# A change to a kernel

A Trainium2 kernel in raw Bass. Each change is traced through the code before it is run; then its result is given, and at the end why.

## The inputs

From the reference program:

~~~python
kernel_name = 'mk_seq_postln_d1_jaxref_r4_80aa3b'
~~~

The reference program's inputs, by name, type and shape:

~~~text
L0_attn_x: float32 [8, 512, 256]
L0_attn_ln1_w: float32 [256]
L0_attn_ln1_b: float32 [256]
L0_attn_Wqk: float32 [64, 256]
L0_attn_bqk: float32 [64]
L0_attn_Wv: float32 [512, 256]
L0_attn_bv: float32 [512]
L0_attn_Wg: float32 [512, 256]
L0_attn_bg: float32 [512]
L0_attn_Wo: float32 [256, 512]
L0_attn_bo: float32 [256]
L0_attn_ln2_w: float32 [256]
L0_attn_ln2_b: float32 [256]
L0_attn_gamma: float32 [4, 64]
L0_attn_beta: float32 [4, 64]
L0_attn_pos_emb: float32 [65]
L0_ffn_Wfc_s: float32 [256, 1024]
L0_ffn_bfc_s: float32 [1024]
L0_ffn_Wproj_s: float32 [1024, 256]
L0_ffn_bproj_s: float32 [256]
L0_ffn_Wr: float32 [256, 8]
L0_ffn_Wfc: float32 [8, 256, 1024]
L0_ffn_bfc: float32 [8, 1024]
L0_ffn_Wproj: float32 [8, 1024, 256]
L0_ffn_bproj: float32 [8, 256]
~~~

## The kernel

This version passes the check below. Parts that the changes do not touch are left out, as marked.

~~~python
from contextlib import ExitStack
import numpy as np
import concourse.bass as bass
from concourse import mybir
F32 = mybir.dt.float32
F32R = mybir.dt.float32r
BF16 = mybir.dt.bfloat16
I32 = mybir.dt.int32
U32 = mybir.dt.uint32
ALU = mybir.AluOpType
ACT = mybir.ActivationFunctionType
AX = mybir.AxisListType.X
P = 128
B, T, D = 8, 512, 256
N = B * T
QK = 64
E = 512
G = 64
MAX_REL = 32
HID = 1024
NE = 8
KD = D // P
KE = E // P
KH = HID // P
TT = T // P
NT = N // P
S = 512
ST = S // P
HS = S // 2
HT = HS // P
SHARED = N // S
FIRST = SHARED - 3
BIG, SMALL, ONES = 12, 8, 7
ROUTED = BIG + SMALL
COLS = BIG * ST + SMALL * HT + ONES
assert BIG % 2 == 0 and SMALL % 2 == 0 and COLS == (2 * N - NE) // P + NE
BLOCKS = ROUTED + ONES
ROW = D + 2
EPS = 1e-5
LO = 32
BR = LO + 1
RSQRT_SEED = float(0x5F3759DF)
BQK, GQ, GK, BQ, BK, L1W, L1B, BG = 0, 2, 4, 6, 8, 10, 12, 14
NVEC = 18
def is_int(n):
    return isinstance(n, int)
def size(r, small):
    return HT if (r >= BIG if is_int(r) else small) else ST
def tiles(r, small):
    if r >= BIG if is_int(r) else small:
        return BIG * (ST - HT) + r * HT
    return r * ST
def tile_of_one(o):
    return BIG * ST + SMALL * HT + o
def need(engine, sem, n):
    if not is_int(n) or n > 0:
        engine.wait_ge(sem, n)
class Links:
    def __init__(self, engine, sem):
        self.engine, self.sem, self.base, self.k, self.loop = engine, sem, 0, 0, None
    def __call__(self, instruction):
        self.k += 1
        instruction.then_inc(self.sem, 1)
        self.engine.wait_ge(self.sem, self.base + self.k)
    def total(self):
        return self.base + self.k
    def at(self, base):
        self.base, self.k = base, 0
    def enter(self, step, first, per_step):
        if not self.loop:
            self.loop = (self.total(), per_step)
        self.at(self.loop[0] + (step - first) * per_step)
    def leave(self):
        assert self.k == self.loop[1], (self.k, self.loop)
    def end(self, steps):
        self.at(self.loop[0] + steps * self.loop[1])
        self.loop = None
def rsqrt(nc, link, y, half, v, tmp):
    link(nc.vector.tensor_single_scalar(half, v.bitcast(I32), 1, ALU.logical_shift_right))
    link(nc.vector.tensor_scalar(y.bitcast(I32), half, -1.0, RSQRT_SEED, ALU.mult, ALU.add))
    for _ in range(3):
        link(nc.vector.tensor_tensor(tmp, y, y, ALU.mult))
        link(nc.vector.scalar_tensor_tensor(tmp, tmp, -0.5, v, ALU.mult, ALU.mult))
        link(nc.vector.scalar_tensor_tensor(y, tmp, 1.5, y, ALU.add, ALU.mult))
def root_refined(nc, link, y, root, v, tmp):
    link(nc.vector.reciprocal(y, root))
    link(nc.vector.tensor_tensor(tmp, y, y, ALU.mult))
    link(nc.vector.scalar_tensor_tensor(tmp, tmp, -0.5, v, ALU.mult, ALU.mult))
    link(nc.vector.scalar_tensor_tensor(y, tmp, 1.5, y, ALU.add, ALU.mult))
# ... lines 90 to 102 left out
def build(nc, a, out):
    ctx = ExitStack()
    def sem(name):
        return ctx.enter_context(nc.semaphore(name))
    XHL = nc.dram_tensor("x1_parts", (B, P, 2 * KD * T), F32, kind="Internal").ap()
    X1D = nc.dram_tensor("x1_rows", (N, ROW), F32, kind="Internal").ap()
    RES = nc.dram_tensor("residual_sums", (N + S, D), F32, kind="Internal").ap()
    BOTH = nc.dram_tensor("output_biases", (NE, D), F32, kind="Internal").ap()
    with ctx:
        keep = lambda n, s, t: ctx.enter_context(nc.sbuf_tensor("k_" + n, s, t))
# ... lines 113 to 116 left out
        SHW = 1 - FIRST % 2
# ... lines 118 to 125 left out
        bank = [ctx.enter_context(nc.psum_tensor(f"bank{i}", [P, 512], F32)) for i in range(8)]
        attention(nc, a, locals())
        experts(nc, a, out, locals())
def attention(nc, a, shared):
# ... lines 130 to 135 left out
    with ExitStack() as ctx:
        sb = lambda n, s, t=F32: ctx.enter_context(nc.sbuf_tensor("s_" + n, s, t))
        sem = lambda n: ctx.enter_context(nc.semaphore(n))
# ... lines 139 to 148 left out
        WR = P - 32
# ... lines 150 to 209 left out
        CONSTS = 5
        def stages(b):
            is_main, ahead = (not is_int(b) or b < B), (not is_int(b) or b < B - 1)
            return is_main, ahead, not is_int(b) or 1 <= b <= B, not is_int(b) or 2 <= b <= B + 1
        SETS, ROWS = (6, B + 2), 32
        def steps(engine, step, last_in_loop=B - 1, end=B + 2):
            for b in range(3):
                step(b)
            with engine.Fori(3, last_in_loop) as b:
                step(b)
            for b in range(last_in_loop, end):
                step(b)
        def rows_of(c):
            lo = c % (P // ROWS) * ROWS
            return slice(lo, lo + 2 * NE)
        def bidx(ap, b):
            return ap[bass.ds(b, 1)].rearrange("b p t d -> (b p) t d")
# ... lines 227 to 232 left out
            def load(done, *pairs):
                for dst, src in pairs:
                    sp.dma_start(dst, src).then_inc(done, 16)
# ... lines 236 to 250 left out
            def first_parts(n):
                done, dst = (((g_mm, 4 * B), (xTh[:, :, :], xTl[:, :, :])), ((o_mm, 2 * B), (uh[:, 0:KD, :], uh[:, KD:, :])))[n]
                sp.wait_ge(*done)
                sp.wait_ge(sh_st, 32 * (B - 2))
                for q in range(2):
                    sp.dma_start(dst[q].bitcast(F32), XHL[n].rearrange("p (q k n) -> q p k n", q=2, k=KD)[q]).then_inc(ld_xT[n], 16)
# ... lines 257 to 268 left out
                def queries_moved():
                    sp.wait_ge(lql_rd, b + 1)
                    sp.dma_start(lq[0:QK, :].bitcast(F32), qkr[QK:P, 1, :]).then_inc(lq_rd, 16)
# ... lines 272 to 321 left out
            def weights_hi(n):
                act.wait_ge(ld_w[n], 16)
                copy(weights[n][0][:], raws[n]).then_inc(wh_rd, 1)
            def x_transposed(b, chunks=range(KD)):
                for c in chunks:
                    act.wait_ge(xT_mm, 2 * b + c + 1)
                    nc.scalar.activation(xT[:, c, :], bank[(7, 0)[c]][:, :], ACT.Identity, scale=vec[:, L1W + c:L1W + c + 1],
                                         bias=vec[:, L1B + c:L1B + c + 1]).then_inc(xT_ev, 1)
                for c in chunks:
                    act.wait_ge(xT_ev, 1 if is_int(b) and b == 0 else 2 * b + c)
                    copy(xTh[:, c, :], xT[:, c, :]).then_inc(xTh_rd, 1)
            def normed(o, i, k, done, tiles=range(TT)):
                for t in tiles:
                    last = nc.scalar.activation(o[:, t, :], i[:, t, :], ACT.Identity, scale=rs[:, k + t:k + t + 1],
                                                bias=shift[:, k + t:k + t + 1])
                last.then_inc(done, 1)
            def expert_chunk(j):
                act.wait_ge(fc_mm, j + 1)
                need(act, hl_rd, j - 1)
                nc.scalar.activation(e_h[j % 2], bank[j % 2][:, :], ACT.Gelu_apprx_tanh, bias=bfc[SHW][:, j:j + 1]).then_inc(h_ev, 1)
                act.wait_ge(h_ev, j + 1)
                need(act, pj_mm, j - 3)
                copy(e_hh[j % 4], e_h[j % 2]).then_inc(hh_rd, 1)
            def beside(*chunks):
                for j in chunks:
                    expert_chunk(j)
# ... lines 348 to 350 left out
                def queries():
                    act.wait_ge(heads_rd, 2 * b + 2)
                    copy(lq[QK:P, :], heads[QK:P, 0, :]).then_inc(lqh_rd, 1)
                def keys():
                    act.wait_ge(kT_mm, b + 1)
                    copy(kT[:, :, :].rearrange("p t (o n) -> p t o n", o=2),
                         bank[4][:, :].rearrange("p (t o n) -> p t o n", t=TT, o=2)[:, :, 1:2, :].to_broadcast([P, TT, 2, QK])).then_inc(kT_ev, 1)
# ... lines 358 to 377 left out
                def ahead_normed():
                    act.wait_ge(scale_rd, b + 2)
                    act.wait_ge(xT_mm, 2 * b + 2)
                    normed(xn, x_in, 0, xn_ready)
# ... lines 382 to 456 left out
            def norm(o, i, k):
                return nc.vector.tensor_scalar(o, i, mean[:, k:k + 1], rs[:, k:k + 1], ALU.subtract, ALU.mult)
            def rstd(lo, hi):
                moments(nc, link, st[:, lo:hi, :], mean[:, lo:hi], var[:, lo:hi], tmp[:, lo:hi])
                rsqrt(nc, link, rs[:, lo:hi], half[:, lo:hi], var[:, lo:hi], tmp[:, lo:hi])
            def stats(tiles, k, wait=None):
                for t, ap in enumerate(tiles):
                    if wait:
                        wait(t)
                    last = nc.vector.bn_stats(st[:, k + t, :], ap)
                link(last)
            def shifts(lo, hi):
                stt(shift[:, lo:hi], mean[:, lo:hi], -1.0, rs[:, lo:hi], ALU.mult, ALU.mult).then_inc(scale_rd, 1)
            def xT_rest(b):
                for c in range(KD):
                    dve.wait_ge(xTh_rd, 2 * b + c + 1)
                    tt(xTl[:, c, :], xT[:, c, :], xTh[:, c, :].bitcast(F32), ALU.subtract).then_inc(xTl_rd, 1)
            def bias_rows(dst, src):
                link(nc.vector.tensor_copy(dst, src))
                tt(dst[LO:BR], src[LO:BR], dst[LO:BR].bitcast(F32), ALU.subtract).then_inc(tab_rd, 1)
            def beside(*chunks):
                for j in chunks:
                    dve.wait_ge(hh_rd, j + 1)
                    tt(e_hl[j % 4], e_h[j % 2], e_hh[j % 4].bitcast(F32), ALU.subtract).then_inc(hl_rd, 1)
# ... lines 481 to 503 left out
                def x1_rest():
                    for k in range(KD):
                        dve.wait_ge(x1h_rd, 2 * c + k + 1)
                        tt(x1l[:, k, :], x1T[:, k, :], x1h[:, k, :].bitcast(F32), ALU.subtract).then_inc(x1l_rd, 1)
# ... lines 508 to 518 left out
                def query_low():
                    dve.wait_ge(lqh_rd, b + 1)
                    tt(qkr[QK:P, 1, :], heads[QK:P, 0, :], lq[QK:P, :].bitcast(F32), ALU.subtract).then_inc(lql_rd, 1)
# ... lines 522 to 570 left out
                def rest(m):
                    dve.wait_ge(uh_rd, 4 * b + m + 1)
                    tt(ul[:, m, :], u[:, m, :], uh[:, m, :].bitcast(F32), ALU.subtract).then_inc(ul_rd, 1)
# ... lines 574 to 593 left out
            def weights_lo(n):
                dve.wait_ge(wh_rd, n + 1)
                tt(weights[n][1][:], raws[n], weights[n][0][:].bitcast(F32), ALU.subtract).then_inc(wl_rd, 1)
# ... lines 597 to 639 left out
            def three(o, wh, wl, xh, xl, start, stop):
                mm(o, wh, xl, start=start, stop=False)
                mm(o, wl, xh, start=False, stop=False)
                return mm(o, wh, xh, start=False, stop=stop)
            def transposes(src, banks, done):
                for c in range(KD):
                    for t in range(TT):
                        last = tr(bank[banks[c]][:, t * P:(t + 1) * P], src[:, t, c * P:(c + 1) * P], ident[:, :])
                    last.then_inc(done, 1)
# ... lines 649 to 668 left out
            def beside(*chunks):
                for j in chunks:
                    fc(j)
                    if j >= 2:
                        proj(j - 2)
# ... lines 674 to 830 left out
                        last_i = mm(bank[7][:, :], parts, x1l[:, k, :], start=False, stop=k == KD - 1)
                    last_i.then_inc(lt_mm, 1)
                if at(B):
                    beside(4, 5)
            def idle_products(n):
                for _ in range(n):
                    last = mm(bank[6][:, 0:D], bo2[:, 0:P], bo2[:, :], start=True, stop=True)
                last.then_inc(warm, 1)
            pe.wait_ge(zeroed, 2)
            idle_products(40)
            pe.wait_ge(ld_v0, 32)
            pe.wait_ge(xn_ready, 1)
            pe.wait_ge(xn_rest, TT // 2)
            transposes(xn, (7, 0), xT_mm)
            idle_products(8)
            for b in range(B + 3):
                step(b)
STEP_LINKS, BLOCK_LINKS, SMALL_LINKS = 33, 10, 6
def experts(nc, a, out, shared):
    ident, logits = (shared[k] for k in ("ident", "logits"))
    wstage, wfc1, wpj1, bfc = (shared[k] for k in ("wstage", "wfc1", "wpj1", "bfc"))
    xTh, xTl, uh, ld_xT = (shared[k] for k in ("xTh", "xTl", "uh", "ld_xT"))
    fc_mm, h_ev, hh_rd, hl_rd, pj_mm, bank = (shared[k] for k in ("fc_mm", "h_ev", "hh_rd", "hl_rd", "pj_mm", "bank"))
    XHL, X1D, RES, BOTH = (shared[k] for k in ("XHL", "X1D", "RES", "BOTH"))
    with ExitStack() as ctx:
        sb = lambda n, s, t=F32: ctx.enter_context(nc.sbuf_tensor("s_" + n, s, t))
        sem = lambda n: ctx.enter_context(nc.semaphore(n))
        SHW = shared["SHW"]
        wfc = [[sb(f"wfc0{p}", [P, KD, HID], F32R) for p in "hl"]]
        wpj = [[sb(f"wpj0{p}", [P, KH, D], F32R) for p in "hl"]]
        wfc.insert(SHW, wfc1)
        wpj.insert(SHW, wpj1)
        acc = sb("acc", [P, NT, D])
        HELD = B // 2
        w_one = acc[:, HELD * ST:, :].rearrange("p t d -> p (t d)").rearrange("p (c n) -> p c n", c=2)
        fc_one, pj_one = w_one[:, 0, :].rearrange("p (k n) -> p k n", k=KD), w_one[:, 1, :].rearrange("p (k n) -> p k n", k=KH)
        pick = acc[:, HELD * ST:, :].rearrange("p t d -> p (t d)").bitcast(BF16).rearrange("p (i n) -> p i n", n=P)
        until_map = sb("until_map", [P, 2 * NT * COLS])
        codes = until_map[:, :].bitcast(BF16).rearrange("p (i n) -> p i n", n=2 * COLS)
        xh, xl = [xTh, uh[:, 0:KD, :]], [xTl, uh[:, KD:, :]]
        xb = [sb(f"xb{i}", [P, ST, ROW]) for i in range(2)]
        RING = 4
        h = [sb(f"h{i}", [P, S]) for i in range(2)]
        hh = [sb(f"hh{i}", [P, S], F32R) for i in range(RING)]
        hl = [sb(f"hl{i}", [P, S], F32R) for i in range(RING)]
        y = sb("y", [P, ST, D])
        gated_bias = sb("gated_bias", [P, ST, D])
        bias_b = [sb(f"bias_b{i}", [P, D]) for i in range(2)]
        xb_one = sb("xb_one", [P, ROW])
        h_one, x_one = (until_map[:, lo * P:(lo + k) * P].rearrange("p (k n) -> p k n", n=P) for lo, k in ((0, KH), (KH, KD)))
        y_one, gated_one, bias_one = (until_map[:, HID + k * D:HID + k * D + D] for k in (1, 2, 3))
        bfc_one, gate_one, step_one = sb("bfc_one", [P, KH]), sb("gate_one", [P, 1]), sb("step_one", [P, 1])
        dest = sb("dest", [P, COLS], I32)
        token = sb("token", [P, COLS], I32)
        second, empty, code, found = (sb(n, [P, COLS]) for n in ("second", "empty", "code", "found"))
        gate = [sb(f"gate{i}", [P, ST]) for i in range(2)]
        step_gate = sb("step_gate", [P, ST])
        gates2 = sb("gates2", [P, NT, 2])
        slot_map = sb("slot_map", [P, 2 * COLS])
        total_of = [acc[:, b * TT:(b + 1) * TT, :].rearrange("p t d -> p (t d)") for b in range(B)]
        own_row = sb("own_row", [P, NT], I32)
        rt = [y[:, i, :].rearrange("p (e t) -> p e t", e=NE) for i in range(4)]
        choice = [xb[0][:, i, 0:NE * NT].rearrange("p (e t) -> p e t", e=NE) for i in range(2)]
        both = sb("both", [P, NE * NT], BF16)
        cnt = sb("cnt", [P, 8, NT])
        small_t = sb("small", [P, max(NE * MOST, BIG * NE)])
        n_big, n_small, n_one, start_big, start_small, start_one = (sb(n, [P, NE]) for n in (
            "n_big", "n_small", "n_one", "start_big", "start_small", "start_one"))
        units_i, odd_i = sb("units_i", [P, NE], I32), sb("odd_i", [P, NE], I32)
        odd, all_odd = sb("odd", [P, NE]), sb("all_odd", [P, 1])
        from_small, from_one, to_big, to_small, to_one = (sb(n, [P, NE]) for n in ("from_small", "from_one", "to_big", "to_small", "to_one"))
        slot, slot_p, slot_c = (sb(n, [P, 2, NT]) for n in ("slot", "slot_p", "slot_c"))
        slot_i = sb("slot_i", [P, 2, NT], I32)
        owner_f = sb("owner_f", [P, BLOCKS])
        owner = sb("owner", [P, BLOCKS], I32)
        cst = sb("cst", [P, a["route"].shape[1]])
        tri = sb("tri", [P, 2, P])
        trib = sb("trib", [P, 2, P], BF16)
        st = sb("mst", [P, NT, 6])
        var, tmp = (sb(n, [P, 3 * TT]) for n in ("mvar", "mtmp"))
        half = sb("mhalf", [P, 3 * TT], I32)
        mean, rs = sb("mmean", [P, NT]), sb("mrs", [P, NT])
        root = sb("mroot", [P, TT])
        last_var, root_rd = sem("last_variances_ready"), sem("last_roots_ready")
        fcb, yb = [bank[i] for i in (0, 1, 4, 5)], [bank[2:4], bank[6:8]]
        ld_tri = sem("masks_loaded")
        ld_c, gates_rd, gates_st = sem("route_consts_loaded"), sem("gates_ready"), sem("gates_stored")
        ld_w = [sem(f"expert_{n}_loaded") for n in ("fc", "pj")]
        ld_b, ld_xb, ld_y = [sem(f"expert_biases_loaded{i}") for i in range(2)], sem("slots_loaded"), [sem(f"results_loaded{i}") for i in range(B)]
        whi_rd = [sem(f"expert_{n}_hi_ready") for n in ("fc", "pj")]
        w_rd = [sem(f"expert_{n}_split") for n in ("fc", "pj")]
        ld_ob, ob_rd, ob_st = sem("output_biases_loaded"), sem("output_biases_added"), sem("output_biases_stored")
        ld_one, ld_one_b, ld_one_x = [sem(f"one_{n}_loaded") for n in ("fc", "pj")], sem("one_biases_loaded"), sem("one_slots_loaded")
        one_t, one_x, one_f, one_h, one_y = (sem(f"one_{n}") for n in ("transposed", "x_ready", "fc_product", "h_ready", "proj_product"))
        one_gate, one_bias, one_ev, one_out = (sem(f"one_{n}") for n in ("gate_ready", "bias_ready", "y_evacuated", "scattered"))
        one_own = sem("vector_own_one")
        t_mm, xh_rd, xl_rd = sem("slots_transposed"), sem("slots_hi_ready"), sem("slots_lo_ready")
        y_ev, y_out, gb_rd = sem("y_evacuated"), sem("results_scattered"), sem("gated_bias_ready")
        cum_rd, tri_rd, st_rd = sem("counts_read"), sem("masks_ready"), sem("statistics_ready")
        meta_rd = sem("slots_meta_ready")
        acc_rd = sem("acc_ready")
        e_rd, both_rd, cum_mm, own_rd = sem("exp_ready"), sem("choices_ready"), sem("counts_product"), sem("owners_ready")
        d_rd = sem("logits_shifted")
        hot_rd, map_mm, map_rd = sem("one_hots_ready"), sem("slot_map_product"), sem("slot_map_ready")
        row_rd, map_ev = sem("row_numbers_ready"), sem("slot_map_evacuated")
        dve_own = sem("vector_own2")
        o_rd, o_out = sem("out_ready"), sem("out_stored")
        row_no_rd, front_out = sem("own_rows_ready"), sem("front_results_added")
        last_rd, last_mm = [sem(f"last_rows_ready{h}") for h in range(2)], sem("last_products")
        block = ctx.enter_context(nc.Block())
        gate_view = X1D[:, D:].rearrange("(t p) w -> p t w", p=P)
        res_view = RES[0:N, :].rearrange("(b t p) d -> b p t d", b=B, p=P)
        out_view = out.rearrange("(b t p) d -> b p t d", b=B, p=P)
        PLAIN = [("fc", j) for j in range(KH)]
        FIRST_T = PLAIN[0:6] + [("T", 0), ("T", 1)] + PLAIN[6:8]
        LATE = range(FIRST + ROUTED, SHARED + ROUTED)
        WITH_T = PLAIN[0:4] + [("T", 0)] + PLAIN[4:6] + [("T", 1)] + PLAIN[6:8]
        ONE_T = PLAIN[0:2] + [("t", 0)] + PLAIN[2:3] + [("F", 0)] + PLAIN[3:4] + [("F", 1), ("T", 0)] + PLAIN[4:5] + [("Y", 0)] + PLAIN[5:6] + [
            ("T", 1)] + PLAIN[6:8]
        ONE_IN = [1, 3, 5, 7, 9, BIG - 2, BIG - 1]
        assert len(ONE_IN) == ONES
        def one_of(r):
            return ONE_IN.index(r) if r in ONE_IN else None
        def side(r):
            return (r + FIRST) % 2
        def uses(r, i):
            return (r - side(i)) * 16
        def buffer(n, i, r):
            return i if r is not None else side(ROUTED) if late(n) else SHW
        def late(n):
            return is_int(n) and n in LATE
        def act_splits(r, small):
            return BIG < r <= ROUTED if is_int(r) else small
        PIECES = [("statistics", (0, 1)), ("statistics", (2,)), ("rstd", (0, 1, 2)), ("statistics", (3, 4)), ("statistics", (5,)),
                  ("rstd", (3, 4, 5)), ("statistics", (6,)), ("rstd", (6,)), ("statistics", (7,)), ("rstd", (7,))]
        AFTER = [(1, 2), (1, 3), (1, 4), (1, 6), (1, 7), (2, 0), (2, 3), (2, 4)]
        SUMS = {(LATE[0] + n, j): piece for (n, j), piece in zip(AFTER, PIECES)}
        NORMS = {(LATE[0] + n, j): b for b, (n, j) in enumerate([(1, 5), (1, 7), (2, 1), (2, 3), (2, 5), (2, 7)])}
        assert len(LATE) == 3 and FIRST == 5 and len(SUMS) == len(PIECES) - 2
        HOT = 2 * NT // KH
        BY_POOL = [(1, j) for j in range(1, KH)] + [(2, j) for j in range(6)]
        def order(blocks_fn, engine):
            for n in range(1, FIRST - 1):
                blocks_fn(n, n % 2, PLAIN, 0)
            blocks_fn(FIRST - 1, (FIRST - 1) % 2, FIRST_T, 0, r_next=0)
            single = lambda r: blocks_fn(r + FIRST, side(r), ONE_T if one_of(r) is not None else WITH_T if r < ROUTED - 1 else PLAIN,
                                         2 * (1 - r % 2), r=r, r_next=r + 1, one=one_of(r))
            for r in (0, 1):
                single(r)
            with engine.Fori(0, (BIG - 4) // 2) as m:
                for i in range(2):
                    r = m * 2 + 2 + i
                    blocks_fn(r + FIRST, side(i), ONE_T if i else WITH_T, 2 * (1 - i), r=r, r_next=r + 1, one=m + 1 if i else None)
            for r in (BIG - 2, BIG - 1, BIG):
                single(r)
            with engine.Fori(0, (SMALL - 2) // 2) as m:
                for i in range(2):
                    r = m * 2 + BIG + 1 + i
                    blocks_fn(r + FIRST, side(i + 1), WITH_T, 2 * i, r=r, r_next=r + 1, small=True)
            single(ROUTED - 1)
            for n in LATE:
                blocks_fn(n, n % 2, PLAIN, 0)
        @block.sync
        def _(sp):
            def parts(n, i):
                src = XHL[bass.ds(n, 1)].rearrange("b p (q n) -> (b p) q n", q=2)
                for q, dst in enumerate((xh, xl)):
                    sp.dma_start(dst[i][:, :, :].bitcast(F32).rearrange("p k n -> p (k n)"), src[:, q, :]).then_inc(ld_xT[i], 16)
            sp.dma_start(cst[:, :], a["route"]).then_inc(ld_c, 16)
            sp.dma_start(tri[:, :, :], a["tri"]).then_inc(ld_tri, 16)
            sp.dma_start(gated_bias[0:NE, 0, :], a["bproj"][0:NE, 0, :]).then_inc(ld_ob, 16)
            sp.dma_start(gated_bias[0:NE, 1, :], a["bproj"][NE][0:1, :].to_broadcast([NE, D])).then_inc(ld_ob, 16)
            for n in range(2, FIRST):
                sp.wait_ge(fc_mm, (n - 1) * KH)
                parts(n, n % 2)
                if n == 2:
                    sp.wait_ge(gates_rd, 1)
                    sp.dma_start(gate_view, gates2[:, :, :]).then_inc(gates_st, 16)
                    sp.wait_ge(ob_rd, 1)
                    sp.dma_start(BOTH, gated_bias[0:NE, 0, :]).then_inc(ob_st, 16)
            sp.wait_ge(own_rd, 1)
            sp.wait_ge(ob_st, 16)
            def expert(r, i, small=False):
                e = sp.value_load(owner[0:1, bass.ds(r, 1)], min_val=0, max_val=NE - 1)
                w = a["wall"][bass.ds(e, 1)].rearrange("e p a n -> (e p) a n")
                for c in range(2):
                    need(sp, w_rd[c], r * 4)
                    sp.dma_start(wstage[:, c, :], w[:, c, :]).then_inc(ld_w[c], 16)
                sp.wait_ge(h_ev, (r + FIRST - 1) * KH)
                sp.dma_start(bfc[i][:, :], a["bfc"][bass.ds(e, 1)].rearrange("e p n -> (e p) n")).then_inc(ld_b[i], 16)
                need(sp, gb_rd, tiles(r - 1, small))
                sp.dma_start(bias_b[i][:, :], BOTH[bass.ds(e, 1)].to_broadcast([P, D])
                             ).then_inc(ld_b[i], 16)
            def expert_of_one(o):
                e = sp.value_load(owner[0:1, bass.ds(o + ROUTED, 1)], min_val=0, max_val=NE - 1)
                w = a["wall"][bass.ds(e, 1)].rearrange("e p a n -> (e p) a n")
                need(sp, one_f, o * 2)
                sp.dma_start(w_one[:, 0, :], w[:, 0, :]).then_inc(ld_one[0], 16)
                need(sp, one_y, o)
                sp.dma_start(w_one[:, 1, :], w[:, 1, :]).then_inc(ld_one[1], 16)
                need(sp, one_h, o * KH)
                sp.dma_start(bfc_one[:, :], a["bfc"][bass.ds(e, 1)].rearrange("e p n -> (e p) n")).then_inc(ld_one_b, 16)
                need(sp, one_bias, o)
                sp.dma_start(bias_one[:, :], BOTH[bass.ds(e, 1)].to_broadcast([P, D])
                             ).then_inc(ld_one_b, 16)
            expert(0, side(0))
            expert(1, side(1))
            sp.wait_ge(map_mm, 1)
            expert_of_one(0)
            with sp.Fori(0, (BIG - 4) // 2) as m:
                for i in range(2):
                    expert(m * 2 + 2 + i, side(i))
                expert_of_one(m + 1)
            for r in (BIG - 2, BIG - 1):
                expert(r, side(r))
                expert_of_one(one_of(r))
            expert(BIG, side(BIG))
            with sp.Fori(0, (SMALL - 2) // 2) as m:
                for i in range(2):
                    expert(m * 2 + BIG + 1 + i, side(i + 1), True)
            expert(ROUTED - 1, side(ROUTED - 1))
            for c in range(2):
                sp.wait_ge(w_rd[c], ROUTED * 4)
                sp.dma_start(wstage[:, c, :], a["wall"][NE][:, c, :]).then_inc(ld_w[c], 16)
            sp.wait_ge(h_ev, LATE[0] * KH - KH)
            w = side(ROUTED)
            sp.dma_start(bfc[w][:, :], a["bfc"][NE]).then_inc(ld_b[w], 16)
            def totals(*batches):
                for b in batches:
                    sp.dma_start(total_of[b].rearrange("p (t d) -> p t d", t=TT), res_view[b]).then_inc(ld_y[b], 16)
            for n in LATE:
                if n == LATE[2]:
                    sp.wait_ge(y_out, 16 * (BIG * ST + SMALL * HT))
                    sp.wait_ge(one_out, 16 * ONES)
                    totals(5, 0, 1, 2)
                sp.wait_ge(fc_mm, (n - 1) * KH)
                parts(n - ROUTED, n % 2)
            totals(3, 4, 6, 7)
            for h in range(2):
                half = slice(h * TT // 2, (h + 1) * TT // 2)
                sp.wait_ge(last_rd[h], TT // 2)
                sp.dma_start(out_view[B - 1][:, half, :], acc[:, (B - 1) * TT:, :][:, half, :]).then_inc(o_out, 16)
            sp.wait_ge(o_out, 16 * (B + 1))
        @block.gpsimd
        def _(pool):
            def gather(r, i):
                need(pool, ld_xb, tiles(r, False) * 16)
                need(pool, t_mm, (r - 1) * 2)
                need(pool, meta_rd, r - 1)
                for t in range(size(r, False)):
                    at = tiles(r, False) + t
                    pool.indirect_dma_start(xb[i][:, t, :], None, X1D, bass.IndirectOffsetOnAxis(token[:, at:at + 1].bitcast(U32), 0),
                                            bounds_check=N - 1).then_inc(ld_xb, 16)
            def scatter(r, i):
                need(pool, y_out, tiles(r, False) * 16)
                need(pool, one_out, sum(at <= r for at in ONE_IN) * 16)
                for t in range(size(r, False)):
                    at = tiles(r, False) + t
                    pool.wait_ge(y_ev, at + 1)
                    pool.indirect_dma_start(RES, bass.IndirectOffsetOnAxis(dest[:, at:at + 1].bitcast(U32), 0), y[:, t, :], None,
                                            bounds_check=N + S - 1, compute_op=ALU.add).then_inc(y_out, 16)
            def gather_one(o):
                need(pool, one_t, o)
                need(pool, one_gate, o)
                at = tile_of_one(o)
                pool.indirect_dma_start(xb_one[:, :], None, X1D, bass.IndirectOffsetOnAxis(token[:, at:at + 1].bitcast(U32), 0),
                                        bounds_check=N - 1).then_inc(ld_one_x, 16)
            def scatter_one(o):
                pool.wait_ge(y_out, tiles(ONE_IN[o], False) * 16)
                need(pool, one_out, o * 16)
                pool.wait_ge(one_ev, o + 1)
                at = tile_of_one(o)
                pool.indirect_dma_start(RES, bass.IndirectOffsetOnAxis(dest[:, at:at + 1].bitcast(U32), 0), y_one[:, :], None,
                                        bounds_check=N + S - 1, compute_op=ALU.add).then_inc(one_out, 16)
            def front_result(n):
                pool.wait_ge(row_no_rd, 1)
                for t in range(ST):
                    at = n * ST + t
                    pool.wait_ge(acc_rd, at + 1)
                    pool.indirect_dma_start(RES, bass.IndirectOffsetOnAxis(own_row[:, at:at + 1].bitcast(U32), 0), acc[:, at % (HELD * ST), :], None,
                                            bounds_check=N + S - 1, compute_op=ALU.add).then_inc(front_out, 16)
            for n, j in BY_POOL:
                pool.wait_ge(hh_rd, n * KH + j + 1)
                pool.wait_ge(hl_rd, n * KH + j)
# ... lines 1115 to 1137 left out
            def bias_rows_gated(r, i, small=False):
                act.wait_ge(meta_rd, r + 1)
                need(act, y_ev, tiles(r, small))
                for t in range(size(r, small)):
                    nc.scalar.activation(gated_bias[:, t, :], bias_b[i][:, :], ACT.Copy, scale=gate[i][:, t:t + 1]).then_inc(gb_rd, 1)
            def weights_hi(r, i, piece):
                c, q = piece // 4, piece % 4
                n = KD * HID // 4
                act.wait_ge(ld_w[c], r * 16 + 16)
                act.wait_ge((fc_mm, pj_mm)[c], (r + FIRST - 1) * KH)
                w = (wfc, wpj)[c][i][0][:].rearrange("p k n -> p (k n)")
                nc.scalar.activation(w[:, q * n:(q + 1) * n], wstage[:, c, q * n:(q + 1) * n], ACT.Copy).then_inc(whi_rd[c], 1)
            def shared_result(n, i):
                act.wait_ge(pj_mm, (n + 1) * KH)
                need(act, front_out, (n + 1 - HELD) * ST * 16)
                for t in range(ST):
                    nc.scalar.activation(acc[:, n % HELD * ST + t, :], yb[i][t // 2][:, t % 2 * D:t % 2 * D + D], ACT.Copy).then_inc(acc_rd, 1)
            def row_numbers(g):
                act.wait_ge(hot_rd, g + 1)
                rows = codes[:, g * HOT:(g + 1) * HOT, COLS:]
                nc.scalar.activation(rows, rows, ACT.Copy, scale=cst[:, ROW_NO:ROW_NO + 1]).then_inc(row_rd, 1)
            def slot_map_out():
                act.wait_ge(map_mm, 1)
                nc.scalar.activation(slot_map[:, :], bank[2][:, 0:2 * COLS], ACT.Copy).then_inc(map_ev, 1)
# ... lines 1162 to 1164 left out
            def one_x_ready(o, b):
                act.wait_ge(one_t, o + 1)
                need(act, one_f, o * 2)
                nc.scalar.activation(x_one[:, :, :].rearrange("p k n -> p (k n)"), b[:, 0:KD * P], ACT.Copy).then_inc(one_x, 1)
# ... lines 1169 to 1215 left out
            def normed(b):
                act.wait_ge(st_rd, [b in rows_ for kind, rows_ in PIECES if kind == "rstd"].index(True) + 1)
                for t in range(TT):
                    at = b * TT + t
                    nc.scalar.activation(acc[:, at, :], total_of[b][:, t * D:(t + 1) * D],
                                         ACT.Identity, scale=rs[:, at:at + 1], bias=mean[:, at:at + 1]).then_inc(o_rd, 1)
                act.wait_ge(o_rd, b * TT + TT)
                act.dma_start(out_view[b], acc[:, b * TT:(b + 1) * TT, :]).then_inc(o_out, 16)
# ... lines 1224 to 1239 left out
        def _(dve):
# ... lines 1241 to 1245 left out
            def shifted_logits():
                by_token = rt[2][:, :, :].rearrange("p e t -> p (e t)").rearrange("p (t e) -> p t e", e=NE)
                link(tt(by_token, logits[:, :, 0:NE], logits[:, :, NE:], ALU.add))
                link(red(cnt[:, 0, :], by_token, AX, ALU.max))
                tt(rt[0][:, :, :], by_token.rearrange("p t e -> p e t"), per_expert(cnt[:, 0, :]), ALU.subtract).then_inc(d_rd, 1)
            def probabilities():
                dve.wait_ge(e_rd, 1)
                link(red(cnt[:, 1, :], over_experts(rt[1][:, :, :]), AX, ALU.add))
                link(nc.vector.reciprocal(cnt[:, 1, :], cnt[:, 1, :]))
                link(tt(rt[0][:, :, :], rt[1][:, :, :], per_expert(cnt[:, 1, :]), ALU.mult))
# ... lines 1256 to 1289 left out
                def first_of(first, n):
                    link(tt(over, n.rearrange("p (e k) -> p e k", e=1).to_broadcast([P, NE, NE]), before, ALU.mult))
                    link(red(first, over, AX, ALU.add))
                def at_most(n, first, limit):
                    link(tt(n, n, first, ALU.add))
                    ts(n, n, float(limit), None, ALU.min)
                    link(ts(first, first, float(limit), None, ALU.min))
                    link(tt(n, n, first, ALU.subtract))
# ... lines 1298 to 1312 left out
                def first_of(first, n):
                    link(tt(over, n.rearrange("p (e k) -> p e k", e=1).to_broadcast([P, NE, NE]), before, ALU.mult))
                    link(red(first, over, AX, ALU.add))
# ... lines 1316 to 1337 left out
                tt(rt[3][:, :, :], rt[3][:, :, :], per_token(to_one[:, :]), ALU.mult)
                link(tt(rt[2][:, :, :], rt[2][:, :, :], per_token(to_big[:, :]), ALU.add))
                link(tt(rt[1][:, :, :], rt[1][:, :, :], rt[3][:, :, :], ALU.add))
                link(tt(rt[2][:, :, :], rt[2][:, :, :], rt[1][:, :, :], ALU.add))
            def slots():
                for k in range(2):
                    link(tt(rt[k][:, :, :], choice[k][:, :, :], rt[2][:, :, :], ALU.mult))
                for k in range(2):
                    last = red(slot[:, k, :], over_experts(rt[k][:, :, :]), AX, ALU.add)
                link(last)
                link(nc.vector.tensor_copy(slot_i[:, :, :], slot[:, :, :]))
                link(nc.vector.tensor_single_scalar(slot_i[:, :, :], slot_i[:, :, :], P - 1, ALU.bitwise_and))
                link(nc.vector.tensor_copy(slot_p[:, :, :], slot_i[:, :, :]))
                link(tt(slot_c[:, :, :], slot[:, :, :], slot_p[:, :, :], ALU.subtract))
            def one_hots(j):
                at = slice(j * HOT, (j + 1) * HOT)
                flat = lambda ap: ap.rearrange("p k t -> p (k t)")[:, at]
                row_of = lambda lo, n: cst[:, lo:lo + n].rearrange("p (o n) -> p o n", o=1).to_broadcast([P, HOT, n])
                each = lambda ap, n: ap.rearrange("p (t o) -> p t o", o=1).to_broadcast([P, HOT, n])
                signed, row = codes[:, at, 0:COLS], codes[:, at, COLS:]
                tt(pick[:, at, :], row_of(IOTA, P), each(flat(slot_p[:, :, :]), P), ALU.is_equal)
                link(tt(row, row_of(IOTA + P, COLS), each(flat(slot_c[:, :, :]), COLS), ALU.is_equal))
                tt(signed, row, each(cst[:, CODE:CODE + 2 * NT][:, at], COLS), ALU.mult).then_inc(hot_rd, 1)
            def slots_of_blocks():
                dve.wait_ge(map_ev, 1)
                signed, row = slot_map[:, 0:COLS], slot_map[:, COLS:2 * COLS]
                ts(second[:, :], signed, 0.0, None, ALU.is_lt)
                ts(empty[:, :], signed, 0.0, None, ALU.is_equal)
                link(stt(code[:, :], signed, -1.0, signed, ALU.mult, ALU.max))
                link(stt(found[:, :], code[:, :], float(P), row, ALU.mult, ALU.add))
                ts(token[:, :], found[:, :], -float(P + 1), 0.0, ALU.add, ALU.max)
                link(tt(code[:, :], empty[:, :], cst[:, SPARE:SPARE + COLS], ALU.mult))
                stt(dest[:, :], found[:, :], -float(P + 1), code[:, :], ALU.add, ALU.add).then_inc(map_rd, 1)
            def owners():
                for lo, n, first in ((0, BIG, start_big), (BIG, SMALL, start_small), (ROUTED, ONES, start_one)):
                    cmp = small_t[:, 0:n * NE].rearrange("p (r e) -> p r e", e=NE)
                    link(tt(cmp, cst[:, BLOCK:BLOCK + n].rearrange("p (r k) -> p r k", k=1).to_broadcast([P, n, NE]),
                            first[:, :].rearrange("p (r k) -> p r k", r=1).to_broadcast([P, n, NE]), ALU.is_ge))
                    link(red(owner_f[:, lo:lo + n], cmp, AX, ALU.add))
                ts(owner[:, :], owner_f[:, :], -1.0, None, ALU.add).then_inc(own_rd, 1)
            def split_piece(r, i, piece, small):
                c, q = piece // 4, piece % 4
                n = KD * HID // 4
                if q == 0:
                    dve.wait_ge(ld_w[c], r * 16 + 16)
                    dve.wait_ge((fc_mm, pj_mm)[c], (r + FIRST - 1) * KH)
                w = [p[:].rearrange("p k n -> p (k n)")[:, q * n:(q + 1) * n] for p in (wfc, wpj)[c][i]]
                src = wstage[:, c, q * n:(q + 1) * n]
                if act_splits(r, small) and piece % 2:
                    dve.wait_ge(whi_rd[c], (r - BIG - 1) * 2 + q // 2 + 1)
                else:
                    link(nc.vector.tensor_copy(w[0], src))
                tt(w[1], src, w[0].bitcast(F32), ALU.subtract).then_inc(w_rd[c], 1)
            def slots_meta(r, i, small):
                nt = size(r, small)
                if not late(r + FIRST):
                    dve.wait_ge(ld_xb, (tiles(r, small) + nt) * 16)
                    need(dve, y_ev, tiles(r - 1, small))
                    first, other = xb[i][:, 0:nt, D], xb[i][:, 0:nt, D + 1]
                    is_second = second[:, bass.ds(tiles(r, small), nt)]
                    link(tt(step_gate[:, 0:nt], other, first, ALU.subtract))
                    link(tt(step_gate[:, 0:nt], step_gate[:, 0:nt], is_second, ALU.mult))
                    tt(gate[i][:, 0:nt], step_gate[:, 0:nt], first, ALU.add).then_inc(meta_rd, 1)
            def triangle():
                dve.wait_ge(ld_tri, 16)
                nc.vector.tensor_copy(trib[:, :, :], tri[:, :, :]).then_inc(tri_rd, 1)
            def masks():
                dve.wait_ge(ld_ob, 32)
                tt(gated_bias[0:NE, 0, :], gated_bias[0:NE, 0, :], gated_bias[0:NE, 1, :], ALU.add).then_inc(ob_rd, 1)
                nc.vector.tensor_copy(own_row[:, :], cst[:, TOK:TOK + NT]).then_inc(row_no_rd, 1)
            beside = {(1, 0): lambda: choose(0), (1, 1): lambda: choose(1), (1, 2): lambda: (triangle(), gates(), masks()),
                      (1, 4): counts, (1, 5): starts, (1, 6): lambda: (small_starts(), slots_in_blocks()), (1, 7): slots, (2, 0): lambda: one_hots(0), **{(2, j + 4): lambda j=j: one_hots(j) for j in range(1, 4)},
                      (3, 0): lambda: one_hots(4), (3, 1): owners, **{(3, j - 3): lambda j=j: one_hots(j) for j in range(5, KH)},
                      (4, 0): slots_of_blocks}
            def y_results(r, i, small=False):
                dve.wait_ge(pj_mm, (r + FIRST + 1) * KH)
                dve.wait_ge(gb_rd, tiles(r, small) + size(r, small))
                need(dve, y_out, tiles(r, small) * 16)
                for t in range(size(r, small)):
                    stt(y[:, t, :], yb[i][t // 2][:, t % 2 * D:t % 2 * D + D], gate[i][:, t:t + 1], gated_bias[:, t, :],
                        ALU.mult, ALU.add).then_inc(y_ev, 1)
            def shared_result(n, i):
                dve.wait_ge(pj_mm, (n + 1) * KH)
                dve.wait_ge(ld_y[n - ROUTED], 16)
                for t in range(ST):
                    tok = acc[:, (n - ROUTED) * ST + t, :]
                    shared_y = yb[i][t // 2][:, t % 2 * D:t % 2 * D + D]
                    tt(tok, shared_y, tok, ALU.add).then_inc(acc_rd, 1)
            def total(piece, batch_rows):
                for b in batch_rows:
                    if piece == "statistics":
                        if b < FIRST:
                            dve.wait_ge(ld_y[b], 16)
                        else:
                            dve.wait_ge(acc_rd, b * TT + TT)
                        for t in range(TT):
                            last = nc.vector.bn_stats(st[:, b * TT + t, :], total_of[b][:, t * D:(t + 1) * D])
                if piece == "statistics":
                    link(last)
                if piece == "rstd":
                    b, n = batch_rows[0], len(batch_rows) * TT
                    at, now = slice(0, n), slice(b * TT, b * TT + n)
                    if b == B - 1:
                        moments(nc, link, st[:, now, :], mean[:, now], var[:, at], tmp[:, at], last_var)
                        dve.wait_ge(root_rd, 2)
                        root_refined(nc, link, rs[:, now], root[:, :], var[:, at], tmp[:, at])
                    else:
                        moments(nc, link, st[:, now, :], mean[:, now], var[:, at], tmp[:, at])
                        rsqrt(nc, link, rs[:, now], half[:, at], var[:, at], tmp[:, at])
                    stt(mean[:, now], mean[:, now], -1.0, rs[:, now], ALU.mult, ALU.mult).then_inc(st_rd, 1)
            def gate_of_one(o):
                dve.wait_ge(ld_one_x, o * 16 + 16)
                need(dve, one_bias, o)
                first, other = xb_one[:, D:D + 1], xb_one[:, D + 1:D + 2]
                is_second = second[:, bass.ds(tile_of_one(o), 1)]
                link_one.at(o * 2)
                link_one(tt(step_one[:, :], other, first, ALU.subtract))
                link_one(tt(step_one[:, :], step_one[:, :], is_second, ALU.mult))
                tt(gate_one[:, :], step_one[:, :], first, ALU.add).then_inc(one_gate, 1)
            def result_of_one(o, b):
                dve.wait_ge(one_y, o + 1)
                dve.wait_ge(one_bias, o + 1)
                need(dve, one_out, o * 16)
                stt(y_one[:, :], b[:, 0:D], gate_one[:, 0:1], gated_one[:, :], ALU.mult, ALU.add).then_inc(one_ev, 1)
            def tokens(n, i, plan, bank0, r=None, r_next=None, small=False, one=None):
                for k, (kind, j) in enumerate(plan):
                    cols = slice(0, P * (ST if r is None else size(r, small)))
                    if kind == "t":
                        gate_of_one(one)
                    if kind == "Y":
                        result_of_one(one, fcb[(bank0 + k) % 4])
                    if kind in ("t", "F", "Y"):
                        continue
                    if kind == "T":
                        cols = slice(0, size(r_next, small) * P)
                        dve.wait_ge(xh_rd, r_next * 2 + j + 1)
                        tt(xl[1 - i][:, j, cols], fcb[(bank0 + k) % 4][:, cols], xh[1 - i][:, j, cols].bitcast(F32), ALU.subtract).then_inc(xl_rd, 1)
                        continue
                    if not (is_int(n) and (n, j) in BY_POOL):
                        dve.wait_ge(hh_rd, n * KH + j + 1)
                        if is_int(n) and (n, j - 1) == BY_POOL[-1]:
                            dve.wait_ge(hl_rd, n * KH + j)
                        tt(hl[j % RING][:, cols], h[j % 2][:, cols], hh[j % RING][:, cols].bitcast(F32), ALU.subtract).then_inc(hl_rd, 1)
                    if is_int(n) and n == 1 and (n, j) in beside:
                        beside[n, j]()
                    if j == 1 and late(n) and n > LATE[0]:
                        shared_result(n - 1, 1 - i)
                    if j == 1 and r is not None and not (is_int(r) and r == 0):
                        y_results(r - 1, 1 - i, small)
                    if j == 1 and is_int(n) and n == LATE[0]:
                        y_results(ROUTED - 1, 1 - i)
                    if is_int(n) and n >= 2 and (n, j) in beside:
                        beside[n, j]()
                    if is_int(n) and (n, j) in SUMS:
                        total(*SUMS[n, j])
                    if r_next is not None:
                        split_piece(r_next, 1 - i, j, small)
                if r_next is not None:
                    slots_meta(r_next, 1 - i, small)
            def counted(n, *args, small=False, **kw):
                if is_int(n):
                    if link.loop:
                        link.end(loops.pop(0))
                    tokens(n, *args, small=small, **kw)
                else:
                    link.enter(n, FIRST + (BIG + 1 if small else 2), SMALL_LINKS if small else BLOCK_LINKS)
                    tokens(n, *args, small=small, **kw)
                    link.leave()
            loops = [BIG - 4, SMALL - 2]
            link_one = Links(dve, one_own)
            shifted_logits()
            probabilities()
            dve.wait_ge(ld_c, 16)
            order(counted, dve)
            dve.wait_ge(ld_y[B - 1], 16)
            at = (B - 1) * TT
            def statistics_of(t):
                dve.wait_ge(acc_rd, at + t + 1)
                return nc.vector.bn_stats(st[:, at + t, :], acc[:, at + t, :])
            for t in range(ST):
                dve.wait_ge(last_mm, t // 2 + 1)
                shared_y = yb[LATE[-1] % 2][t // 2][:, t % 2 * D:t % 2 * D + D]
                tt(acc[:, at + t, :], shared_y, acc[:, at + t, :], ALU.add).then_inc(acc_rd, 1)
                if t:
                    statistics_of(t - 1)
            link(statistics_of(ST - 1))
            total(*PIECES[-1])
            dve.wait_ge(st_rd, [kind for kind, rows_ in PIECES].count("rstd"))
            for t in range(at, at + TT // 2):
                ts(acc[:, t, :], acc[:, t, :], rs[:, t:t + 1], mean[:, t:t + 1],
                   ALU.mult, ALU.add).then_inc(last_rd[0], 1)
        @block.tensor
        def _(pe):
            mm = nc.tensor.matmul
            def project(n, i, j, r, small):
                w = buffer(n, i, r)
                pe.wait_ge(hl_rd, n * KH + j + 1)
                if j == 0:
                    if r is not None or late(n):
                        pe.wait_ge(w_rd[1], ((ROUTED if late(n) else r) + 1) * 4)
                    if late(n) and n < LATE[0] + 2:
                        pe.wait_ge(y_ev, tiles(n - FIRST - 1, False))
                    elif late(n):
                        pe.wait_ge(acc_rd, (n - 1 - ROUTED) * ST)
                    elif r is None or (is_int(r) and r < 2):
                        need(pe, acc_rd, (n - 1) * ST)
                    else:
                        pe.wait_ge(y_ev, tiles(r - 1, small))
                    if is_int(n) and n == 2:
                        pe.wait_ge(cum_rd, 1)
                    if is_int(n) and n == 4:
                        pe.wait_ge(map_ev, 1)
                for t in range(ST if r is None else size(r, small)):
                    o = yb[i][t // 2][:, t % 2 * D:t % 2 * D + D]
                    cols = slice(t * P, (t + 1) * P)
                    hs = (hh[j % RING], hl[j % RING], hh[j % RING])
                    for p, ws in enumerate((1, 0, 0)):
                        last = mm(o, hs[p][:, cols], wpj[w][ws][:, j, :], start=j == 0 and p == 0 and t % 2 == 0,
                                  stop=j == KH - 1 and p == 2, skip_group_check=True)
                last.then_inc(pj_mm, 1)
            map_after = {(3, 2): range(3), (3, 3): (3,), (3, 4): (4,), (3, 6): (5,), (3, 7): (6, 7)}
            def slots_of_one(o, kind, j, b):
                if kind == "t":
                    pe.wait_ge(ld_one_x, o * 16 + 16)
                    for c in range(KD):
                        last = nc.tensor.transpose(b[:, c * P:(c + 1) * P], xb_one[:, c * P:(c + 1) * P], ident[:, :])
                    last.then_inc(one_t, 1)
                if kind == "F":
                    if j == 0:
                        pe.wait_ge(one_x, o + 1)
                        pe.wait_ge(ld_one[0], o * 16 + 16)
                    for c in range(KH // 2):
                        rows = slice((j * (KH // 2) + c) * P, (j * (KH // 2) + c + 1) * P)
                        for q in range(KD):
                            last = mm(b[:, c * P:(c + 1) * P], fc_one[:, q, rows], x_one[:, q, :], start=q == 0, stop=q == KD - 1)
                    last.then_inc(one_f, 1)
                if kind == "Y":
                    pe.wait_ge(one_h, o * KH + KH)
                    pe.wait_ge(ld_one[1], o * 16 + 16)
                    for c in range(KH):
                        last = mm(b[:, 0:D], h_one[:, c, :], pj_one[:, c, :], start=c == 0, stop=c == KH - 1)
                    last.then_inc(one_y, 1)
            def tokens(n, i, plan, bank0, r=None, r_next=None, small=False, one=None):
                w = buffer(n, i, r)
                before = PLAIN if r is None else FIRST_T if is_int(r) and r == 0 else WITH_T
                for k, (kind, j) in enumerate(plan):
                    if k >= 4:
                        okind, oj = plan[k - 4]
                        if okind == "fc":
                            pe.wait_ge(h_ev, n * KH + oj + 1)
                        elif okind == "t":
                            pe.wait_ge(one_x, one + 1)
                        elif okind == "F":
                            pe.wait_ge(one_h, one * KH + (oj + 1) * (KH // 2))
                        elif okind == "Y":
                            pe.wait_ge(one_ev, one + 1)
                        else:
                            pe.wait_ge(xl_rd, r_next * 2 + oj + 1)
                    else:
                        okind, oj = before[k - 4]
                        if okind == "fc":
                            pe.wait_ge(h_ev, (n - 1) * KH + oj + 1)
                        else:
                            pe.wait_ge(xl_rd, r * 2 + oj + 1)
                    b = fcb[(bank0 + k) % 4]
                    if kind in ("t", "F", "Y"):
                        slots_of_one(one, kind, j, b)
                        continue
                    if kind == "T":
                        if j == 0:
                            pe.wait_ge(ld_xb, (tiles(r_next, small) + size(r_next, small)) * 16)
                        for t in range(size(r_next, small)):
                            last = nc.tensor.transpose(b[:, t * P:(t + 1) * P], xb[1 - i][:, t, j * P:(j + 1) * P], ident[:, :])
                        last.then_inc(t_mm, 1)
                        continue
                    if j == 0:
                        if r is None:
                            pe.wait_ge(ld_xT[i], ((n - ROUTED if late(n) else n) - i) * 16 + 32)
                        if late(n):
                            pe.wait_ge(w_rd[0], (ROUTED + 1) * 4)
                        if r is not None:
# ... lines 1619 to 1667 left out
KEY = 0
MOST = N // P
FULL = KEY + NE
BEFORE = FULL + MOST
BLOCK = BEFORE + NE * NE
TOK = BLOCK + BIG
IOTA = TOK + NT
SPARE = IOTA + P + COLS
ROW_NO = SPARE + COLS
CODE = ROW_NO + 1
GO_ON = CODE + 2 * NT
LAST = GO_ON + NE * NT
# ... lines 1680 to 1702 left out
def layout(i):
    f = {k: np.asarray(v) for k, v in i.items()}
    A, F = "L0_attn_", "L0_ffn_"
# ... lines 1706 to 1708 left out
    g, be, bqk = f[A + "gamma"], f[A + "beta"], f[A + "bqk"]
# ... lines 1710 to 1724 left out
    return {"x": f[A + "x"].reshape(N, D), "vec": vec, "wqk": wqk, "wv": chunks(f[A + "Wv"].T), "wg": chunks(f[A + "Wg"].T),
            "wo": chunks(f[A + "Wo"].T), "rows": rows, "ext": np.tile(ext, G),
            "ln2": np.repeat(np.stack([f[A + "ln2_w"], f[A + "ln2_b"]])[None], P, 0), "wr": chunks(f[F + "Wr"]),
            "wall": wall, "bfc": bfc, "bproj": bproj}
def kernel(**inputs):
# ... lines 1730 to 1733 left out
    aps = {k: nc.dram_tensor(k, v.shape, mybir.dt.from_np(v.dtype), kind="ExternalInput").ap() for k, v in arrays.items()}
    out = nc.dram_tensor("out", (N, D), F32, kind="ExternalOutput").ap()
# ... lines 1736 to 1739 left out
~~~

## The check

Each version is built for the chip and then run in the instruction-level simulator with its race detector on. The run must end, and the outputs must be finite and agree with the reference within bounds. A version can fail by a data race, a semaphore race, a deadlock, NaN or inf, wrong values, a read of memory that it has not written, or a refusal by the build. The simulator fills memory that was never written with NaN and refuses most reads of bytes that still belong to an earlier tile. The race detector takes semaphore waits and drains, with what follows from them, as order. Queue order serves between TensorE's matmuls and transposes, except in the row-tile case below; on another engine it does not order a compute instruction's write after an earlier compute instruction's read, whatever the distance. It also counts as data races, when nothing orders them, two engines on one PSUM bank and 32-partition quadrant, reads included; two matmuls from different row tiles of one tiling mode into one bank and quadrant; and two Pool instructions in which different Q7 cores both read or both write the same 16 partitions, the cores being counted from each operand's start partition. A wait on an engine's compute instruction covers its earlier compute instructions. Most reads of SBUF or PSUM bytes last written under another tensor's name are refused, padding included.

## Change 1, to the kernel above

~~~diff
--- before.py
+++ after.py
@@ -968,7 +968,7 @@
         NORMS = {(LATE[0] + n, j): b for b, (n, j) in enumerate([(1, 5), (1, 7), (2, 1), (2, 3), (2, 5), (2, 7)])}
         assert len(LATE) == 3 and FIRST == 5 and len(SUMS) == len(PIECES) - 2
         HOT = 2 * NT // KH
-        BY_POOL = [(1, j) for j in range(1, KH)] + [(2, j) for j in range(6)]
+        BY_POOL = [(1, j) for j in range(1, KH)] + [(2, j) for j in range(KH)]
         def order(blocks_fn, engine):
             for n in range(1, FIRST - 1):
                 blocks_fn(n, n % 2, PLAIN, 0)
~~~

### Trace

1. The single hunk alters `BY_POOL`. The second list grows from `range(6)` to `range(KH)`, so (2,6) and (2,7) join (1,1)…(1,7) and (2,0)…(2,5). It touches the Pool loop `for n, j in BY_POOL`, the DVE test `(n, j) in BY_POOL`, the hand-back test `(n, j - 1) == BY_POOL[-1]`, the buffers `hl[2]` and `hl[3]`, and semaphore `hl_rd`.

2. Numbering: KH = 8, and chunk (n,j) makes `hl_rd` reach n*8+j+1. Chunk (2,5) gives 22, (2,6) gives 23, (2,7) gives 24 and (3,0) gives 25.

3. Entry to Pool. The first trip is (1,1), with `pool.wait_ge(hh_rd, 10)` and `pool.wait_ge(hl_rd, 9)`. Value 9 is reached by the DVE increment of (1,0), so Pool's increments come after it. A middle trip, (2,3), waits for `hh_rd` 20 and `hl_rd` 19. The last trip is now (2,7), waiting for 24 and 23. Entry and the Pool chain itself are sound. The Pool body lies in omitted lines, but DVE, PE and these waits fix its role as the `hl` subtraction. An SBUF-only subtraction is legal on Pool, as (2,5) already was.

4. Does DVE skip the new chunks? In block 2 it plans `PLAIN`; (2,6) and (2,7) are in `BY_POOL`, so the `if not (...)` body is skipped. There is no double increment, and the totals stay the same. A deadlock from the count is excluded.

5. Work left on DVE in block 2: `one_hots(2)` at (2,6) and `one_hots(3)` at (2,7) now run without the former `hh_rd`/`hl_rd` waits. They write `pick` (the second half of `acc`) and `codes` (`until_map`), and `shared_result` on ACT writes only `acc[:, n % HELD * ST + t]`, the first half for n<4. The inputs `slot_p`, `slot_c` and `cst` come from linked DVE work or the `ld_c` wait. Running these earlier meets no conflict in the printed lines.

6. Exit from Pool. Before the change, at (2,6), `(n, j - 1)` = (2,5) equalled `BY_POOL[-1]`, so DVE issued `dve.wait_ge(hl_rd, 22)`, ordering its increment 23 after Pool's 22. Now `BY_POOL[-1]` is (2,7). The only DVE chunk after it is (3,0), where `(n, j - 1)` is (3,-1). The tuples differ, and no later chunk matches either. The hand-back wait is never emitted.

7. Could another wait order DVE's (3,0) after Pool's (2,7)? DVE does `dve.wait_ge(hh_rd, 25)`, then the `tt` into `hl[0]` with `.then_inc(hl_rd, 1)`. `hh_rd` 25 comes from ACT's copy of chunk 24. The ACT chunk code for this phase is left out, but the printed `expert_chunk` has the form `need(act, hl_rd, j - 1)` and `need(act, pj_mm, j - 3)`: for chunk 24 these are 23 and 21. Value 23 is Pool's (2,6), freeing `h[0]`; chunk 23 uses `h[1]`. `pj_mm` 21 covers project (2,4), freeing slot 0 of the ring. Neither requires `hl_rd` 24.

8. Could PE close it by running project (2,7) before fc (3,0)? The exact placement in `tokens` is left out. In the attention part, `fc(j)` precedes `proj(j - 2)`, and the ring of four together with the `j - 3` wait fits the same lag. With it, fc (3,0) precedes project (2,7), so ACT can proceed to `hh_rd` 25 without it. The DVE `link` waits use its own semaphore, `hot_rd` belongs to DVE, and `parts(3)` waits only for `fc_mm` 16. Nothing printed closes it.

9. Consequence: with Pool slow on (2,7), `hl_rd` stands at 23, and DVE's (3,0) can raise it to 24. PE's `pe.wait_ge(hl_rd, 24)` in project (2,7) is then met by DVE's increment while Pool still writes `hl[3]`. The engines are independent streams ordered only by semaphores, as the Trainium architecture overview in the Trainium skill states. With the hand-back wait lost, these two engines' increments of `hl_rd` are thus unordered, and PE's wait for 24 can be met by either. The possible early read of `hl[3]` follows from that ambiguity.

10. Weighing: no space, shape or total changes. The fault is the lost DVE/Pool hand-over on `hl_rd` at the boundary between blocks 2 and 3. The semaphore race exists whatever the timing; the data race on `hl[3]` is its consequence and ranks second. The forecast is a semaphore race, with the omitted ACT and PE lines as the remaining uncertainty.

Verdict before the run: it fails with a semaphore race (chance of passing: 5 in 100).

### Result

The version failed with a semaphore race.

~~~text
SemaphoreRace: DVE (I-6490) increments semaphore 105:hl_ready from 24 to 25 and is not ordered after PE (I-8127)'s wait for it >= 24, which can be met by Pool (I-4269) (incremented it to 24) and also by this update: on hardware the wait may pass after either.
~~~

## Trying a fix

Step 6 found it: PE's wait for 24 should count Pool's chunk (2,7), but DVE's 24-to-25 increment belongs to (3,0), where `(n, j - 1)` never equals `BY_POOL[-1]`. The repair must compare the flat predecessor across blocks, restoring the wait; the extended `BY_POOL` stays.

~~~diff
--- before.py
+++ after.py
@@ -1476,5 +1476,5 @@
                     if not (is_int(n) and (n, j) in BY_POOL):
                         dve.wait_ge(hh_rd, n * KH + j + 1)
-                        if is_int(n) and (n, j - 1) == BY_POOL[-1]:
+                        if is_int(n) and divmod(n * KH + j - 1, KH) == BY_POOL[-1]:
                             dve.wait_ge(hl_rd, n * KH + j)
                         tt(hl[j % RING][:, cols], h[j % 2][:, cols], hh[j % RING][:, cols].bitcast(F32), ALU.subtract).then_inc(hl_rd, 1)
~~~

At (3,0) the predecessor number is 23, so `divmod` gives (2,7) and DVE waits for `hl_rd` 24 before its own increment. That orders the increment after those that PE's wait counts. Pool's (2,7) needs nothing from DVE's (3,0), so no cycle appears in the printed lines. No count or buffer changes. The remaining risk is a second race from `one_hots(2)` and `one_hots(3)` running without their former waits; it looks small. Chance of passing: 91 in 100.

The patched version passed the check.

The run confirms the hand-back wait at (3,0), and no second fault showed; `one_hots(2)` and `one_hots(3)` without their former waits passed too. The patched version was not run on a chip. The patch cures the fault: the wait is issued before DVE's increment. It holds DVE's (3,0) subtraction, and what follows it in DVE's queue, until Pool's (2,7) has completed, and keeps the whole change. No other printed place needs mending.

## Why change 1 failed

The rule behind the message is this: an increment that a wait does not count, but that can also meet it, must be ordered after that wait, or after the increments that it counts. The overview page of the Trainium skill supplies the ground: engines are independent and meet only through semaphores. Before the change the hand-over fell inside block 2, where (2,6) matched and DVE waited for 22.

On a chip. A chip is likely exposed too: if DVE's increment comes while Pool is still writing `hl[3]`, PE passes at 24 and multiplies unfinished data. No run shows this (not run).

The trace in hindsight. Step 6 decided it and holds: "The tuples differ, and no later chunk matches either". Its words "The only DVE chunk after it is (3,0)" are wrong, since (3,0) is only the first of many; the conclusion does not depend on them. Steps 7 and 8 borrowed the lag from the attention part's `expert_chunk` and `beside`, because ACT's lines here and part of PE's `tokens`, with the placement of `project`, are left out. The first result settles that doubt: nothing orders DVE's increment after PE's wait. Step 3 took Pool's body as the subtraction by inference; the message confirms only that Pool increments `hl_ready`. Step 5 saw no conflict in the `one_hots` calls that lost their waits, and the patched version passed with them so.

To carry over. When work on a shared semaphore is moved between engines up to a block's end, evaluate the hand-over test at the first chunk after the move, across the block boundary, and confirm that its wait is really issued or that another wait gives the same order.
